# A change to a kernel

A Trainium2 kernel in raw Bass. Each change is traced through the code before it is run; then its result is given, and at the end why.

## The inputs

From the reference program:

~~~python
kernel_name = 'mk_decoder_postln_d1_seqx_r4_85ff9e'
~~~

The reference program's inputs, by name, type and shape:

~~~text
x: float32 [32, 128, 256]
ctx_1024: float32 [32, 128, 256]
L0_attn_W_in: float32 [1024, 256]
L0_attn_W_conv: float32 [512, 1, 4]
L0_attn_b_conv: float32 [512]
L0_attn_W_x: float32 [32, 512]
L0_attn_W_dt: float32 [512, 512]
L0_attn_b_dt: float32 [512]
L0_attn_W_out: float32 [256, 512]
L0_attn_A_log: float32 [512, 16]
L0_attn_D: float32 [512]
L0_xattn_w_q: float32 [256, 256]
L0_xattn_b_q: float32 [256]
L0_xattn_w_k: float32 [256, 256]
L0_xattn_b_k: float32 [256]
L0_xattn_w_v: float32 [256, 256]
L0_xattn_b_v: float32 [256]
L0_xattn_w_o: float32 [256, 256]
L0_xattn_b_o: float32 [256]
L0_ffn_w1: float32 [1024, 256]
L0_ffn_b1: float32 [1024]
L0_ffn_w2: float32 [256, 1024]
L0_ffn_b2: float32 [256]
~~~

## The kernel

This version passes the check below. Parts that the changes do not touch are left out, as marked.

~~~python
import concourse.bass as bass
from concourse import mybir
from contextlib import ExitStack
def decoder_layer(nc, xT_d, x_d, ctxT_d, w_inT_d, w_conv_d, b_conv_d, w_xT_d, w_dtT_d, b_dt_d, w_outT_d,
                  A_log_d, D_d, wq_d, bq_d, wk_d, bk_d, wv_d, bv_d, wo_d, bo_d, w1_d, b1_d, w2_d, b2_d,
                    out_d, x2_d, b_rows_d, wints_d):
    fp32, bf16 = mybir.dt.float32, mybir.dt.bfloat16
    ALU, ACT, AX = mybir.AluOpType, mybir.ActivationFunctionType, mybir.AxisListType
    SEQS, L, DM = x_d.shape
    P = 128
    KM = DM // P
    DI = w_dtT_d.shape[0]
    C = DI // P
    NS = A_log_d.shape[1]
    TAPS = w_conv_d.shape[1]
    B = 4
    TOK = B * L
    TILES = SEQS // B
    H, DH = 16, DM // 16
    HG = 4
    NG = H // HG
    HP = P // DH
    VW = DH + 1
    CT = 32
    FF = w1_d.shape[0]
    FC = FF // P
    PAD = TAPS - 1
    BG = 4
    N_CONSTS_V = 7
    NP = NS // 2
    LN_EPS = 1e-5
    Q_EPS = 1e-8
    BIG = 2.0 ** 60
    MAGIC = 1.5 * 2.0 ** 23
    MASKED = -4.0e9
    ctx = ExitStack()
    with ctx:
        def sb(name, shape, dt=fp32):
            return ctx.enter_context(nc.sbuf_tensor(name, shape, dt))
        def sem(name):
            return ctx.enter_context(nc.semaphore(name))
# ... lines 42 to 44 left out
        w_out = sb("w_out", [P, C, DM])
        w_att = sb("w_att", [P, 4, KM, DM])
# ... lines 47 to 53 left out
        bv = sb("bv", [P, DM])
        bo = sb("bo", [P, DM])
        b1 = sb("b1", [P, FC])
        identf = sb("identf", [P, P])
# ... lines 58 to 66 left out
        xres = sb("xres", [P, B, DM])
# ... lines 68 to 70 left out
        xg = sb("xg", [P, 2, C, 2, TOK])
# ... lines 72 to 76 left out
        x2all = Bb[:, :, :].rearrange("p n t -> p (n t)").rearrange("p (s d) -> p s d", d=DM)
# ... lines 78 to 82 left out
        r1 = xres
# ... lines 84 to 87 left out
        x1 = sb("x1", [P, DM])
        x1b = sb("x1b", [P, 2, DM])
        x1T = sb("x1T", [P, KM, L])
        qT = x1T
# ... lines 92 to 146 left out
        bank = [ctx.enter_context(nc.psum_tensor(f"bank{i}", [P, 512], fp32)) for i in range(8)]
        pb, ob = bank[0], bank[1]
# ... lines 149 to 151 left out
        sbank = [bank[5], bank[6]]
        ab = bank[7]
# ... lines 154 to 160 left out
        b_stored = sem("b_stored")
        b_spread = [sem(f"b_spread{g}") for g in range(NS // BG)]
        kb_in = [sem("kb_in0"), sem("kb_in1")]
        x2_stored = [sem("x2_stored0"), sem("x2_stored1")]
        x2_back = sem("x2_back")
        out_stored = [sem("out_stored0"), sem("out_stored1")]
        consts = sem("consts")
        blocks_zero = sem("blocks_zero")
        consts_v = sem("consts_v")
# ... lines 170 to 175 left out
        kv_full = sem("kv_full")
# ... lines 177 to 201 left out
        r1_done = sem("r1_done")
# ... lines 203 to 211 left out
        q_copied = sem("q_copied")
        s_full = sem("s_full")
        max_done = sem("max_done")
        exp_done = sem("exp_done")
        pt_full = sem("pt_full")
        pt_copied = sem("pt_copied")
        ot_full = sem("ot_full")
        ot_copied = sem("ot_copied")
# ... lines 220 to 225 left out
        r2_done = sem("r2_done")
# ... lines 227 to 259 left out
        class Tile:
            def __init__(self, r, k):
                self.r, self.k = r, k
                self.t = 2 * r + k
                self.half = r + k // 2
                self.slot = k % 2
            def next(self):
                return Tile(self.r, self.k + 1)
            def prev(self):
                return Tile(self.r, self.k - 1)
        def counted(eng, count):
            eng.reg_add(count, count, 1)
# ... lines 272 to 282 stand in the diff
                    first_product(g, f)
            def sequences(g):
                for b in range(B):
                    second_product(g, b)
            chunks(FIRST)
            with eng.Fori(0, (TILES - 2) // 2) as r:
                for k in range(2):
                    chunks(Tile(r, k + 1))
                    sequences(Tile(r, k))
            chunks(LAST)
            sequences(LAST.prev())
# ... lines 294 to 307 stand in the diff
            for chunk, at in enumerate(DT_AT):
# ... lines 309 to 316 stand in the diff
            c, n = divmod(p + LEAD, NS)
            if c < C:
                return t, c, n
            return (t.next(), 0, n) if has_next else None
# ... lines 321 to 326 left out
        WEIGHTS += [(w_att[:, i, :, :], rows(w)) for i, w in enumerate((wq_d, wk_d, wv_d, wo_d))]
# ... lines 328 to 332 left out
        def _(sp):
            def load_xT(f):
                sp.dma_start(xT[:, f.slot, :, :], rows(xT_d)[:, :, bass.ds(f.t * TOK, TOK)]).then_inc(xT_in[f.slot], 16)
            def load_ctx(f):
                sp.dma_start(ctxT[:, :, :], rows(ctxT_d)[:, :, bass.ds(f.t * TOK, TOK)]).then_inc(ctx_in, 16)
            def load_xres(f):
                sp.dma_start(xres[:, :, :], x_d.rearrange("s l d -> l s d")[:, bass.ds(f.t * B, B), :])\
                    .then_inc(xres_in, 16)
            def store_b(f):
# ... lines 342 to 361 stand in the diff
                        sp.dma_start(KB[DH * h:DH * h + DH, b % 2, m, h, :],
                                     kT[DH * h:DH * h + DH, m, b * L:b * L + L]).then_inc(kb_in[b % 2], 16)
            def store_x2(a, b):
# ... lines 365 to 399 stand in the diff
                sp.dma_start(dst, src).then_inc(weights, 16)
            load_ctx(FIRST)
            load_xres(FIRST)
            sp.wait_ge(wq_copied, 8)
            sp.dma_start(wints_d, wq_flat).then_inc(wq_stored, 16)
# ... lines 405 to 435 stand in the diff
                    sp.wait_ge(x3_done, B * g.t + B)
                    sp.dma_start(out_d.rearrange("s l d -> l s d")[:, bass.ds(B * g.t, B), :], x3[k])\
                        .then_inc(out_stored[k], 16)
            for s in range(2):
                sp.wait_ge(out_stored[s], 16 * TILES // 2)
        @block.gpsimd
        def _(pool):
            nc.gpsimd.memset(identf[:, :], 0.0).then_inc(consts, 1)
            nc.gpsimd.memset(mask[:, :, :], 0.0).then_inc(consts, 1)
            pool.wait_ge(consts, 2)
            nc.gpsimd.affine_select(out=identf[:, :], in_=identf[:, :], compare_op=ALU.not_equal, fill=1.0,
                                    base=0, pattern=[[-1, P]], channel_multiplier=1).then_inc(consts, 1)
            nc.gpsimd.affine_select(out=mask[:, :, :], in_=mask[:, :, :], compare_op=ALU.is_ge, fill=MASKED,
                                    base=0, pattern=[[0, HG], [-1, L]], channel_multiplier=1).then_inc(consts, 1)
            pool.wait_ge(consts, 4)
            nc.gpsimd.tensor_copy(identb[:, :], identf[:, :]).then_inc(consts, 1)
            def silu(f, chunk, has_prev):
# ... lines 453 to 455 left out
                nc.gpsimd.tensor_tensor(xg[:, f.slot, chunk, :, :], zz[:, :, :], sg[:, :, :], ALU.mult)\
                    .then_inc(xg_done, 1)
            def dt_x(t, c):
                pool.wait_ge(dt_done, C * t.t + c + 1)
                nc.gpsimd.tensor_tensor(v[:, c % 2, :], dt[:, c % 2, :], xg[:, t.slot, c, 0, :], ALU.mult)\
                    .then_inc(v_done, 1)
            def drive(t, c, n, first=False):
# ... lines 463 to 467 left out
                if not (first and c == 0 and n < 4):
                    pool.wait_ge(scan_done, s - 3)
                nc.gpsimd.tensor_tensor(u[:, n % 4, :], v[:, c % 2, :], Bb[:, n, :], ALU.mult).then_inc(u_done, 1)
# ... lines 471 to 485 stand in the diff
                                silu(t.next(), chunk, has_prev)
                    at = dt_piece(p)
                    if at and at[1] == 5 and (has_next or not at[2]):
                        dt_x(t.next() if at[2] else t, at[0])
            pool.wait_ge(wq_copied, 8)
            pool.wait_ge(wq_stored, 16)
            nc.gpsimd.memset(KB[:, :, :, :, :], 0.0).then_inc(blocks_zero, 1)
            for c in range(C):
                silu(FIRST, c, False)
            dt_x(FIRST, 0)
# ... lines 496 to 503 stand in the diff
            nc.gpsimd.partition_all_reduce(g2, hmax, P, bass.bass_isa.ReduceOp.max).then_inc(g2_done, 1)
            pool.wait_ge(b2q_done, 1)
            pool.wait_ge(x2_back, 16 * TILES)
            with pool.Fori(0, TILES) as g:
                pool.wait_ge(r3_done, B * g)
                nc.gpsimd.tensor_tensor(x2b, x2all[:, bass.ds(B * g, B), :],
                                        b2q.unsqueeze(1).to_broadcast([P, B, DM]), ALU.add).then_inc(x2b_done, 1)
        @block.scalar
        def _(act):
# ... lines 513 to 515 left out
            for i in range(8):
                act.wait_ge(wq_full, i + 1)
                src = bank[4 + i % 4][:, 0:KM * P].bitcast(bf16)
                if i < 4:
                    nc.scalar.copy(w1q[:, :, 2 * i * P:(2 * i + 2) * P], src.rearrange("p (k f) -> p k f", k=KM))\
                        .then_inc(wq_copied, 1)
                else:
                    nc.scalar.copy(w2q[:, 2 * (i - 4):2 * (i - 4) + 2, :], src.rearrange("p (f o) -> p f o", f=2))\
                        .then_inc(wq_copied, 1)
            def front(f, chunk, piece):
                j = C * f.t + chunk
                if piece == 0:
                    act.wait_ge(xp_full, j + 1)
                    act.wait_ge(conv_step, TAPS * j)
                    nc.scalar.copy(pad[:, :, PAD:], fx[:, :].rearrange("p (b l) -> p b l", b=B)).then_inc(x_copied, 1)
                if piece == 1:
                    act.wait_ge(rp_full, j + 1)
                    act.wait_ge(xg_done, j)
                    nc.scalar.copy(zz[:, 1, :], fr[:, :]).then_inc(res_copied, 1)
# ... lines 535 to 543 left out
            def b_copy(f):
                act.wait_ge(bp_full, f.t + 1)
                act.wait_ge(b_stored, 16 * f.t)
                nc.scalar.copy(b_sb[:, :], fx[0:NS, :]).then_inc(b_copied, 1)
# ... lines 548 to 558 left out
            def keys(t, m, has_prev):
                act.wait_ge(kv_full, C * t.t + KM + m + 1)
# ... lines 561 to 565 left out
            def decay(t, c, n, first=False):
# ... lines 567 to 569 left out
                if not (first and c == 0 and n < 4):
# ... lines 571 to 580 left out
            def exps(i, g):
                act.wait_ge(max_done, NG * i + g + 1)
                for h in range(HG):
                    nc.scalar.activation(Pr[:, g % 2, h, :], sbank[g % 2][:, h * L:h * L + L], ACT.Exp,
                                         bias=nmax[:, g % 2, h:h + 1]).then_inc(exp_done, 1)
            def pt_copy(i, g):
                act.wait_ge(pt_full, NG * i + g + 1)
                nc.scalar.copy(PT[:, g % 2, :, :], pb[:, :].rearrange("p (h l) -> p h l", h=HG)).then_inc(pt_copied, 1)
            def ot_copy(i, g):
                act.wait_ge(ot_full, NG * i + g + 1)
# ... lines 591 to 627 stand in the diff
                    if p in KV_AT and KV_AT[p] >= 2:
                        keys(t, KV_AT[p] - 2, has_prev)
                    if p == B_AT and has_next:
                        b_copy(t.next())
                    at = dt_piece(p)
                    if at and (has_next or not at[2]):
                        dt_stage(t.next() if at[2] else t, *at[:2], has_prev or at[2])
            for c in range(C):
                for piece in (0, 1, 5, 7):
                    front(FIRST, c, piece)
            b_copy(FIRST)
            act.wait_ge(consts_v, N_CONSTS_V)
            for piece in (1, 3):
                dt_stage(FIRST, 0, piece, False)
# ... lines 642 to 650 stand in the diff
                               bank[4 + g % 2][:, :].bitcast(bf16).rearrange("p (k t) -> p k t", k=KM))\
                    .then_inc(xqt_copied, 1)
            act.wait_ge(i1_done, 1)
            act.wait_ge(x2_back, 16 * TILES)
            for g in range(TILES):
                if g:
                    act.wait_ge(xq_done, g)
                nc.scalar.activation(xr, x2all[:, B * g:B * g + B, :].rearrange("p s d -> p (s d)"), ACT.Relu,
# ... lines 659 to 661 left out
            xq_copy(TILES - 1)
            act.wait_ge(i2_done, 1)
            def relu_h(g, f):
                i = FC * g.t + f
                act.wait_ge(h_full, i + 1)
                if f >= 2 or g is not FIRST:
                    act.wait_ge(hq_done, i - 1)
                nc.scalar.activation(hr[:, f % 2, :], bank[f % 4][:, :], ACT.Relu, bias=b1h[:, f:f + 1],
# ... lines 670 to 679 left out
        def _(dve):
# ... lines 681 to 692 left out
                ins.then_inc(wq_step, 1)
                dve.wait_ge(wq_step, steps[0])
            nc.vector.memset(eps[:, :], LN_EPS).then_inc(consts_v, 1)
            nc.vector.memset(pad[:, :, 0:PAD], 0.0).then_inc(consts_v, 1)
            nc.vector.memset(mxs[:, B:B + 1], 0.0).then_inc(consts_v, 1)
            nc.vector.memset(Va[:, :, :, :, :], 1.0).then_inc(consts_v, 1)
            nc.vector.memset(dA[:, :, :].rearrange("p s (b l) -> p (s b) l", b=B)[:, :, 0:1], 0.0).then_inc(consts_v, 1)
            dve.wait_ge(weights, ALL_WEIGHTS)
            nc.vector.tensor_scalar(bq[:, :], bq[:, :], float(DH) ** -0.5, None, ALU.mult).then_inc(consts_v, 1)
            dve.wait_ge(consts_a, 1)
            nc.vector.tensor_scalar(A[:, :, :], A[:, :, :], -1.0, None, ALU.mult).then_inc(consts_v, 1)
            for raw, ints, steps_, recip, n_out, wide in ((w1raw, w1i, sw1, rw1, FC, DM), (w2raw, w2i, sw2, rw2, KM, FF)):
# ... lines 705 to 711 left out
            def front(f, chunk, piece):
                j = C * f.t + chunk
                if 1 <= piece <= TAPS:
# ... lines 715 to 721 left out
                    src = pad[:, :, tap:tap + L]
# ... lines 723 to 744 left out
            def values(t, pair, has_prev):
                dve.wait_ge(kv_full, C * t.t + pair + 1)
# ... lines 747 to 772 left out
            def gate(t, c):
                j = C * t.t + c
                dve.wait_ge(sum_done, NP * j + NP)
                nc.vector.scalar_tensor_tensor(y1[:, :], xg[:, t.slot, c, 0, :], Dc[:, c:c + 1], ysum[:, :],
                                               ALU.mult, ALU.add).then_inc(y1_done, 1)
                dve.wait_ge(y1_done, j + 1)
                nc.vector.tensor_tensor(xg[:, t.slot, c, 1, :], y1[:, :], xg[:, t.slot, c, 1, :], ALU.mult)\
                    .then_inc(y_done, 1)
            def residual1(a, b):
# ... lines 782 to 788 stand in the diff
                value = counted(dve, norms[which])
                dve.wait_ge(consts_v, N_CONSTS_V)
                dve.wait_ge(ln_stats[which], value)
                nc.vector.bn_aggr(mv[which][:, :], st[which][:, :]).then_inc(ln_mv[which], 1)
            def normed(which, i, dst, row, done):
                dve.wait_ge(ln_rs[which], i + 1)
                nc.vector.tensor_scalar(dst, row, mv[which][:, 0:1], rs[which][:, :], ALU.subtract, ALU.mult)\
# ... lines 796 to 817 stand in the diff
                    dve.wait_ge(rden_done, i + 1)
# ... lines 819 to 831 stand in the diff
                        dve.wait_ge(x2_stored[b % 2], 16 * (2 * a.t))
                    normed(1, i, x2[:, b % 2, :], r2[:, b % 2, :], x2_done)
                    dve.wait_ge(x2_done, i + 1)
                    nc.vector.tensor_reduce(mxs[:, b:b + 1], x2[:, b % 2, :], AX.X, ALU.max).then_inc(mx_done, 1)
# ... lines 836 to 842 stand in the diff
                    if n % 2 == 0 and n:
                        add_pair(t, c, n // 2 - 1)
                    if n == 0 and (c or has_prev):
# ... lines 846 to 854 stand in the diff
                        for chunk, piece in front_pieces(p):
                            front(t.next(), chunk, piece)
                    at = dt_piece(p)
                    if at and (has_next or not at[2]):
                        dt_stage(t.next() if at[2] else t, *at[:2], has_prev or at[2])
            for c in range(C):
                for piece in (1, 2, 3, 4, 6):
                    front(FIRST, c, piece)
            for piece in (2, 4):
                dt_stage(FIRST, 0, piece, False)
# ... lines 865 to 873 stand in the diff
            link(nc.vector.tensor_scalar(sc1, sw1[:, :], s1, None, ALU.mult))
            link(nc.vector.reciprocal(r8, sc1))
# ... lines 876 to 879 left out
            for o in range(KM):
                ins = nc.vector.tensor_scalar(sw2d[:, o * P:o * P + P], identf[:, :], sw2[:, o:o + 1], None, ALU.mult)
            ins.then_inc(sw2d_done, 1)
            for g in range(TILES):
# ... lines 884 to 889 left out
            with dve.Fori(0, TILES) as g:
                for f in range(FC):
                    dve.wait_ge(hm_full, FC * g + f + 1)
                    nc.vector.tensor_reduce(hm[:, f, bass.ds(g, 1)], bank[f % 4][:, :], AX.X, ALU.max)\
                        .then_inc(hm_done, 1)
            dve.wait_ge(hm_done, FC * TILES)
# ... lines 896 to 922 left out
            def output(g, b):
# ... lines 924 to 928 left out
                nc.vector.tensor_tensor(r3[:, b, :], bank[6 + b % 2][:, 0:DM], sc2, ALU.mult).then_inc(o_scaled, 1)
# ... lines 930 to 934 left out
                dve.wait_ge(consts_v, N_CONSTS_V)
# ... lines 936 to 942 left out
            def output_step(g, b):
# ... lines 944 to 946 left out
                if b == B - 1:
                    rows_out(g, b)
                    dve.wait_ge(out_stored[1 - g.slot], 16 * (g.prev().half + 1))
            ffn_loop(dve, round_h, output_step)
        @block.tensor
        def _(pe):
            mm = nc.tensor.matmul
            pe.wait_ge(consts, 5)
            pe.wait_ge(consts_v, N_CONSTS_V)
# ... lines 956 to 972 left out
            def x_half(f, chunk):
                if chunk == 0:
                    pe.wait_ge(xT_in[f.slot], 16 * (f.half + 1))
# ... lines 976 to 984 left out
            def keys_values(t, i):
                if i == 0:
                    pe.wait_ge(ctx_in, 16 * (t.t + 1))
                if i < 2:
                    for s in range(2):
                        b = 2 * i + s
                        for k in range(KM):
                            ins = mm(fx[:, s * DM:s * DM + DM], ctxT[:, k, b * L:b * L + L], w_att[:, 2, k, :],
                                     start=k == 0, stop=k == KM - 1)
                else:
                    m = i - 2
                    for k in range(KM):
                        ins = mm(fx[:, :], w_att[:, 1, k, m * P:m * P + P], ctxT[:, k, :],
                                 start=k == 0, stop=k == KM - 1)
                ins.then_inc(kv_full, 1)
            def b_proj(f):
                pe.wait_ge(xg_done, C * f.t + C)
                for k in range(C):
                    ins = mm(fx[0:NS, :], w_xb[:, k, :], xg[:, f.slot, k, 0, :], start=k == 0, stop=k == C - 1)
                ins.then_inc(bp_full, 1)
            def dt_proj(t, c):
                for k in range(C):
                    ins = mm(fr[:, :], w_dt[:, k, c * P:c * P + P], xg[:, t.slot, k, 0, :],
                             start=k == 0, stop=k == C - 1)
                ins.then_inc(dtp_full, 1)
            def add_states(t, c, k, has_prev):
# ... lines 1011 to 1013 left out
                    pe.wait_ge(y1_done, C * t.t + c)
                mm(ysum[:, :], identf[:, :], he[:, k % 4, :], start=k == 0, stop=k == NP - 1).then_inc(sum_done, 1)
# ... lines 1016 to 1028 stand in the diff
                if g == 0:
                    pe.wait_ge(q_copied, KM * i + KM)
# ... lines 1031 to 1096 stand in the diff
                    ins.then_inc(wo_full, 1)
            def x_bank_free(t, p, has_next):
                used = [(at, "kv", i) for at, i in KV_AT.items()]
                if has_next:
                    used += [(at, "x", chunk) for chunk, at in enumerate(FRONT_AT)] + [(B_AT, "B", 0)]
                before = sorted(x for x in used if x[0] < p)
                if not before:
                    if t is not FIRST:
# ... lines 1105 to 1107 left out
                if kind == "x":
                    pe.wait_ge(x_copied, C * t.next().t + i + 1)
                elif kind == "kv":
# ... lines 1111 to 1113 left out
            def res_bank_free(t, p, has_next):
                used = [(DT_AT[c], "dt", c) for c in range(1, C)]
                if has_next:
                    used += [(at + 1, "res", chunk) for chunk, at in enumerate(FRONT_AT)]
                before = sorted(x for x in used if x[0] < p)
                _, kind, i = before[-1] if before else (0, "dt", 0)
                if kind == "res":
# ... lines 1121 to 1136 stand in the diff
                                x_bank_free(t, p, has_next)
                                x_half(t.next(), chunk)
                            if piece == 1:
                                res_bank_free(t, p, has_next)
                                res_half(t.next(), chunk)
                    if p in KV_AT:
                        x_bank_free(t, p, has_next)
                        keys_values(t, KV_AT[p])
                    if p == B_AT and has_next:
                        x_bank_free(t, p, has_next)
                        b_proj(t.next())
                    at = dt_piece(p)
                    if at and at[1] == 0 and (has_next or not at[2]):
                        res_bank_free(t, p, has_next)
                        dt_proj(t.next() if at[2] else t, at[0])
            for c in range(C):
                if c:
                    pe.wait_ge(x_copied, c)
                x_half(FIRST, c)
                if c:
                    pe.wait_ge(res_copied, c)
                res_half(FIRST, c)
            pe.wait_ge(x_copied, C)
            b_proj(FIRST)
            pe.wait_ge(res_copied, C)
            dt_proj(FIRST, 0)
# ... lines 1163 to 1171 stand in the diff
                if g >= 2:
                    pe.wait_ge(xqt_copied, g - 1)
                dst = bank[4 + g % 2][:, :].bitcast(bf16).rearrange("p (k t) -> p k t", k=KM)
                for b in range(B):
                    for k in range(KM):
                        ins = nc.tensor.transpose(dst[:, k, b * L:b * L + L], xq[:, b * DM + k * P:b * DM + k * P + P],
                                                  identb[:, :])
                ins.then_inc(xqt_full, 1)
            pe.wait_ge(xqt_copied, TILES)
            mm(bank[5][:, 0:DM], onesf, sw2d, start=True, stop=True).then_inc(sw2_full, 1)
            def products(dst, g, f, full):
                for k in range(KM):
                    ins = mm(dst[:, :], w1q[:, k, f * P:f * P + P], xqT[:, k, bass.ds(g * TOK, TOK)],
                             start=k == 0, stop=k == KM - 1)
                ins.then_inc(full, 1)
            def tile_max(g, first):
                for f in range(FC):
                    if not (first and f < 4):
                        pe.wait_ge(hm_done, FC * g + f - 3)
                    products(bank[f % 4], g, f, hm_full)
            pe.wait_ge(wq_back, 16)
            tile_max(0, True)
            with pe.Fori(1, TILES) as g:
                tile_max(g, False)
            pe.wait_ge(hm_done, FC * TILES)
# ... lines 1197 to 1212 left out
def kernel(x, ctx_1024, L0_attn_W_in, L0_attn_W_conv, L0_attn_b_conv, L0_attn_W_x, L0_attn_W_dt, L0_attn_b_dt,
# ... lines 1214 to 1220 left out
    S, L, D = x.shape
# ... lines 1222 to 1246 left out
~~~

## The check

Each version is built for the chip and then run in the instruction-level simulator with its race detector on. The run must end, and the outputs must be finite and agree with the reference within bounds. A version can fail by a data race, a semaphore race, a deadlock, NaN or inf, wrong values, a read of memory that it has not written, or a refusal by the build. The simulator fills memory that was never written with NaN and refuses most reads of bytes that still belong to an earlier tile.

## Change 1, to the kernel above

~~~diff
--- before.py
+++ after.py
@@ -272,11 +272,13 @@
             return eng.snap(count)
         FIRST, LAST = Tile(0, 0), Tile(TILES // 2 - 1, 1)
         def main_loop(eng, step):
-            step(FIRST, True, False)
-            with eng.Fori(0, (TILES - 2) // 2) as r:
-                for k in (1, 2):
-                    step(Tile(r, k), True, True)
-            step(LAST, False, True)
+            step(FIRST, True, False, False)
+            step(FIRST.next(), True, True, False)
+            with eng.Fori(0, (TILES - 4) // 2) as r:
+                for k in (2, 3):
+                    step(Tile(r, k), True, True, True)
+            step(Tile(TILES // 2 - 1, 0), True, True, True)
+            step(LAST, False, True, True)
         def ffn_loop(eng, first_product, second_product):
             def chunks(g):
                 for f in range(FC):
@@ -294,14 +296,15 @@
             sequences(LAST)
         SLOTS = C * NS
         LEAD = 2
-        FRONT_AT = (0, 12, 24, 32)
+        FRONT_AT = (9, 18, 26, 34)
         FRONT_PIECES = 9
-        KV_AT = {2: 0, 18: 1, 44: 2, 46: 3}
-        DT_AT = (51, 7, 19, 34)
+        KV_AT = {1: 0, 16: 1, 46: 2, 48: 3}
+        DT_AT = (51, 2, 21, 36)
         DT_PIECES = 6
-        B_AT = 42
-        ATT_AT = (3, 14, 26, 37)
-        ATT_PIECES = 27
+        B_AT = 44
+        ATT_AT = (3, 19, 35, 51)
+        ATT_PIECES = 37
+        WOUT_AT = (1, 3, 4, 5)
         def front_pieces(p):
             return [(chunk, p - at) for chunk, at in enumerate(FRONT_AT) if 0 <= p - at < FRONT_PIECES]
         def dt_piece(p):
@@ -309,8 +312,18 @@
                 if 0 <= p - at < DT_PIECES:
                     return chunk, p - at, chunk == 0
             return None
-        def att_pieces(p):
-            return [(b, p - at) for b, at in enumerate(ATT_AT) if 0 <= p - at < ATT_PIECES]
+        def att_pieces(t, p, has_prev, has_tail):
+            found = []
+            if has_tail:
+                found += [(t.prev().prev(), b, p + SLOTS - at) for b, at in enumerate(ATT_AT)]
+            if has_prev:
+                found += [(t.prev(), b, p - at) for b, at in enumerate(ATT_AT)]
+            return [x for x in found if 0 <= x[2] < ATT_PIECES]
+        def last_att_pieces():
+            for p in range(ATT_AT[-1] + ATT_PIECES):
+                yield from att_pieces(LAST.next(), p, True, p < SLOTS)
+        def is_first(a):
+            return isinstance(a.t, int) and a.t == 0
         def chunk_before(t, c):
             return (t, c - 1) if c else (t.prev(), C - 1)
         def ahead(t, p, has_next):
@@ -342,20 +355,21 @@
                 sp.wait_ge(b_copied, f.t + 1)
                 sp.dma_start(b_rows_d[bass.ds(f.t, 1), :, :].rearrange("a n t -> (a n) t"), b_sb[:, :])\
                     .then_inc(b_stored, 16)
-                sp.wait_ge(b_stored, 16 * (f.t + 1))
             def spread_b(f, g, first):
+                if g == 0:
+                    sp.wait_ge(b_stored, 16 * (f.t + 1))
                 if not first:
                     sp.wait_ge(u_done, NS * (C * f.t - 1) + BG * (g + 1))
                 sp.dma_start(Bb[:, BG * g:BG * g + BG, :],
                              b_rows_d[bass.ds(f.t, 1), BG * g:BG * g + BG, :].rearrange("a n t -> (a n) t")
                              .partition_broadcast(P)).then_inc(b_spread[g], 16)
-            def key_blocks(a, b, first=False):
+            def key_blocks(a, b):
                 if b == 0:
                     sp.wait_ge(wq_stored, 16)
                     sp.wait_ge(kv_copied, C * a.t + C)
-                    if first:
-                        sp.wait_ge(blocks_zero, 1)
-                if b >= 2 or not first:
+                if b == 0 and is_first(a):
+                    sp.wait_ge(blocks_zero, 1)
+                else:
                     sp.wait_ge(s_full, NG * (B * a.t + b - 1))
                 for m in range(KM):
                     for h in range(HP):
@@ -365,35 +379,36 @@
                 sp.wait_ge(x2_done, B * a.t + b + 1)
                 sp.dma_start(x2_d[bass.ds(B * a.t + b, 1), :, :].rearrange("a l d -> (a l) d"), x2[:, b % 2, :])\
                     .then_inc(x2_stored[b % 2], 16)
-            def step(t, has_next, has_prev, load=True):
-                a = t.prev()
-                if load:
+            def step(t, has_next, has_prev, has_tail):
+                if not isinstance(t.t, int) or t.t + 2 < TILES:
                     if has_prev:
                         sp.wait_ge(b_copied, t.t + 1)
                     load_xT(t.next().next())
                 if has_prev:
+                    a = t.prev()
+                    key_blocks(a, 1)
+                    if has_tail:
+                        store_x2(a.prev(), 2)
                     key_blocks(a, 2)
+                    if has_tail:
+                        store_x2(a.prev(), 3)
+                    key_blocks(a, 3)
                     store_x2(a, 0)
-                    key_blocks(a, 3)
+                if has_next:
+                    store_b(t.next())
+                    sp.wait_ge(kv_full, C * t.t + C)
+                    load_ctx(t.next())
+                    spread_b(t.next(), 0, False)
+                key_blocks(t, 0)
+                if has_next:
+                    spread_b(t.next(), 1, False)
+                if has_prev:
+                    store_x2(a, 1)
                     sp.wait_ge(x1_done, B * t.t)
                     load_xres(t)
-                    store_x2(a, 1)
-                if has_next:
-                    sp.wait_ge(kv_full, C * t.t + C)
-                    load_ctx(t.next())
-                    store_b(t.next())
-                    spread_b(t.next(), 0, False)
-                    spread_b(t.next(), 1, False)
-                key_blocks(t, 0, not has_prev)
-                if has_prev:
-                    store_x2(a, 2)
                 if has_next:
                     spread_b(t.next(), 2, False)
-                key_blocks(t, 1, not has_prev)
-                if has_next:
                     spread_b(t.next(), 3, False)
-                if has_prev:
-                    store_x2(a, 3)
             load_xT(FIRST)
             load_xT(FIRST.next())
             for dst, src in WEIGHTS:
@@ -405,31 +420,29 @@
             store_b(FIRST)
             for g in range(NS // BG):
                 spread_b(FIRST, g, True)
-            step(FIRST, True, False)
-            with sp.Fori(0, (TILES - 4) // 2) as r:
-                for k in (1, 2):
-                    step(Tile(r, k), True, True)
-            step(Tile(TILES // 2 - 2, 1), True, True)
-            step(Tile(TILES // 2 - 2, 2), True, True, load=False)
-            step(LAST, False, True, load=False)
+            main_loop(sp, step)
+            def x2_from_dram(first, last):
+                for slot in range(2):
+                    sp.wait_ge(x2_stored[slot], 16 * B * last // 2)
+                for g in range(first, last):
+                    sp.dma_start(x2all[:, B * g:B * g + B, :],
+                                 x2_d.rearrange("s l d -> l s d")[:, B * g:B * g + B, :]).then_inc(x2_back, 16)
             sp.wait_ge(u_done, NS * C * TILES)
             sp.dma_start(b2, b2_d.partition_broadcast(P)).then_inc(b2_in, 16)
-            for s in range(2):
-                sp.wait_ge(x2_stored[s], 16 * (SEQS - B) // 2)
-            for g in range(TILES - 1):
-                sp.dma_start(x2all[:, B * g:B * g + B, :],
-                             x2_d.rearrange("s l d -> l s d")[:, B * g:B * g + B, :]).then_inc(x2_back, 16)
-            for b in range(2, B):
-                key_blocks(LAST, b)
-                store_x2(LAST, b - 2)
-            for b in range(2, B):
-                store_x2(LAST, b)
+            x2_from_dram(0, TILES - 2)
+            key_blocks(LAST, 1)
+            store_x2(LAST.prev(), 2)
+            key_blocks(LAST, 2)
+            store_x2(LAST.prev(), 3)
+            x2_from_dram(TILES - 2, TILES - 1)
+            key_blocks(LAST, 3)
+            store_x2(LAST, 0)
+            store_x2(LAST, 1)
             sp.wait_ge(s_full, NG * SEQS)
             sp.dma_start(wq_flat, wints_d).then_inc(wq_back, 16)
-            for s in range(2):
-                sp.wait_ge(x2_stored[s], 16 * SEQS // 2)
-            sp.dma_start(x2all[:, SEQS - B:, :], x2_d.rearrange("s l d -> l s d")[:, SEQS - B:, :])\
-                .then_inc(x2_back, 16)
+            store_x2(LAST, 2)
+            store_x2(LAST, 3)
+            x2_from_dram(TILES - 1, TILES)
             with sp.Fori(0, TILES // 2) as r:
                 for k in range(2):
                     g = Tile(r, k)
@@ -471,15 +484,14 @@
             def x1_bias(a, b):
                 pool.wait_ge(x1_done, B * a.t + b + 1)
                 nc.gpsimd.tensor_tensor(x1b[:, b % 2, :], x1[:, :], bo[:, :], ALU.add).then_inc(x1b_done, 1)
-            def step(t, has_next, has_prev):
+            def step(t, has_next, has_prev, has_tail):
                 for p in range(SLOTS):
                     at = ahead(t, p, has_next)
                     if at:
                         drive(*at, first=not has_prev and at[0] is t)
-                    if has_prev:
-                        for b, piece in att_pieces(p):
-                            if piece == 5:
-                                x1_bias(t.prev(), b)
+                    for a, b, piece in att_pieces(t, p, has_prev, has_tail):
+                        if piece == 6:
+                            x1_bias(a, b)
                     if has_next:
                         for chunk, piece in front_pieces(p):
                             if piece == 8:
@@ -496,8 +508,9 @@
             for n in range(LEAD):
                 drive(FIRST, 0, n, first=True)
             main_loop(pool, step)
-            for b in range(B):
-                x1_bias(LAST, b)
+            for a, b, piece in last_att_pieces():
+                if piece == 6:
+                    x1_bias(a, b)
             pool.wait_ge(run_max, TILES)
             nc.gpsimd.partition_all_reduce(g1, mxs[:, B:B + 1], P, bass.bass_isa.ReduceOp.max).then_inc(g1_done, 1)
             pool.wait_ge(hmax_done, 1)
@@ -591,37 +604,37 @@
                 nc.scalar.copy(OTs[:, g, :], ob[:, 0:L]).then_inc(ot_copied, 1)
             def attention(a, b, n):
                 i = B * a.t + b
-                if n == 3:
+                if n == 4:
                     norm(0, i)
-                if n == 6:
+                if n == 7:
                     act.wait_ge(x1T_full, i + 1)
-                    nc.scalar.copy(x1T[:, :, :], pb[:, 0:KM * L].rearrange("p (k l) -> p k l", k=KM))\
+                    nc.scalar.copy(x1T[:, :, :], ab[:, 0:KM * L].rearrange("p (k l) -> p k l", k=KM))\
                         .then_inc(x1T_copied, 1)
-                if n == 8:
+                if n == 9:
                     act.wait_ge(q_full, i + 1)
                     for m in range(KM):
-                        nc.scalar.activation(qT[:, m, :], ob[:, m * L:m * L + L], ACT.Identity,
+                        nc.scalar.activation(qT[:, m, :], ab[:, m * L:m * L + L], ACT.Identity,
                                              bias=bq[:, m:m + 1], scale=float(DH) ** -0.5).then_inc(q_copied, 1)
-                if 15 <= n < 15 + NG:
-                    ot_copy(i, n - 15)
-                if 13 <= n < 13 + NG:
-                    pt_copy(i, n - 13)
-                if 11 <= n < 11 + NG:
-                    exps(i, n - 11)
-                if n == 22:
+                for g in range(NG):
+                    if n == 12 + 2 * g:
+                        exps(i, g)
+                    if n == 15 + 2 * g:
+                        pt_copy(i, g)
+                    if n == 18 + 2 * g:
+                        ot_copy(i, g)
+                if n == 30:
                     act.wait_ge(ont_full, i + 1)
                     nc.scalar.copy(OnT, ab[:, 0:KM * L].rearrange("p (k l) -> p k l", k=KM))\
                         .then_inc(ont_copied, 1)
-                if n == 25:
+                if n == 34:
                     norm(1, i)
-            def step(t, has_next, has_prev):
+            def step(t, has_next, has_prev, has_tail):
                 for p in range(SLOTS):
                     at = ahead(t, p, has_next)
                     if at:
                         decay(*at, first=not has_prev and at[0] is t)
-                    if has_prev:
-                        for b, piece in att_pieces(p):
-                            attention(t.prev(), b, piece)
+                    for at in att_pieces(t, p, has_prev, has_tail):
+                        attention(*at)
                     if has_next:
                         for chunk, piece in front_pieces(p):
                             front(t.next(), chunk, piece)
@@ -642,9 +655,8 @@
             for n in range(LEAD):
                 decay(FIRST, 0, n, first=True)
             main_loop(act, step)
-            for p in range(SLOTS):
-                for b, piece in att_pieces(p):
-                    attention(LAST, b, piece)
+            for at in last_att_pieces():
+                attention(*at)
             def xq_copy(g):
                 act.wait_ge(xqt_full, g + 1)
                 nc.scalar.copy(xqT[:, :, g * TOK:g * TOK + TOK],
@@ -782,7 +794,7 @@
                 dve.wait_ge(wout_full, B * a.t + b + 1)
                 if b == 0:
                     dve.wait_ge(xres_in, 16 * (a.t + 1))
-                nc.vector.tensor_tensor(r1[:, b, :], bank[b % 2][:, 0:DM], xres[:, b, :],
+                nc.vector.tensor_tensor(r1[:, b, :], sbank[b % 2][:, 0:DM], xres[:, b, :],
                                         ALU.add).then_inc(r1_done, 1)
             def norm(which, row):
                 nc.vector.bn_stats(st[which][:, :], row).then_inc(ln_stats[which], 1)
@@ -796,22 +808,22 @@
                     .then_inc(done, 1)
             def attention(a, b, n):
                 i = B * a.t + b
-                if 1 <= n <= B and b == 0:
-                    residual1(a, n - 1)
-                if n == 2:
+                if b == 0 and n - 1 in WOUT_AT:
+                    residual1(a, WOUT_AT.index(n - 1))
+                if n == 3:
                     if b == 0:
-                        dve.wait_ge(r1_done, B * a.t + 2)
+                        dve.wait_ge(r1_done, B * a.t + 1)
                     norm(0, r1[:, b, :])
-                if n == 4:
-                    if b:
+                if n == 5:
+                    if b or not is_first(a):
                         dve.wait_ge(x1b_done, i)
                     normed(0, i, x1[:, :], r1[:, b, :], x1_done)
-                if 10 <= n < 10 + NG:
-                    g = n - 10
+                if n in (11, 13, 15, 17):
+                    g = (n - 11) // 2
                     dve.wait_ge(s_full, NG * i + g + 1)
                     nc.vector.tensor_reduce(nmax[:, g % 2, :], sbank[g % 2][:, :].rearrange("p (h l) -> p h l", h=HG),
                                             AX.X, ALU.max, negate=True).then_inc(max_done, 1)
-                if n == 20:
+                if n == 28:
                     dve.wait_ge(oq_full, i + 1)
                     heads = ab[:, :].rearrange("p (h w) -> p h w", h=H)
                     nc.vector.reciprocal(rden[:, :].unsqueeze(2), heads[:, :, DH:DH + 1]).then_inc(rden_done, 1)
@@ -819,13 +831,13 @@
                     nc.vector.tensor_tensor(On.rearrange("p (h d) -> p h d", h=H), heads[:, :, 0:DH],
                                             rden[:, :].unsqueeze(2).to_broadcast([P, H, DH]), ALU.mult)\
                         .then_inc(on_done, 1)
-                if n == 24:
+                if n == 33:
                     dve.wait_ge(wo_full, i + 1)
                     dve.wait_ge(x1b_done, i + 1)
                     nc.vector.tensor_tensor(r2[:, b % 2, :], ab[:, 0:DM], x1b[:, b % 2, :], ALU.add).then_inc(r2_done, 1)
                     dve.wait_ge(r2_done, i + 1)
                     norm(1, r2[:, b % 2, :])
-                if n == 26:
+                if n == 36:
                     if b >= 2:
                         dve.wait_ge(x2_stored[b % 2], 16 * (2 * a.t + b // 2))
                     else:
@@ -836,7 +848,7 @@
                     if b == B - 1:
                         dve.wait_ge(mx_done, i + 1)
                         nc.vector.tensor_reduce(mxs[:, B:B + 1], mxs[:, :], AX.X, ALU.max).then_inc(run_max, 1)
-            def step(t, has_next, has_prev):
+            def step(t, has_next, has_prev, has_tail):
                 for p in range(SLOTS):
                     c, n = divmod(p, NS)
                     scan(t, c, n, has_prev)
@@ -846,9 +858,8 @@
                         add_pair(*chunk_before(t, c), NP - 1)
                     if n == 2 and (c or has_prev):
                         gate(*chunk_before(t, c))
-                    if has_prev:
-                        for b, piece in att_pieces(p):
-                            attention(t.prev(), b, piece)
+                    for at in att_pieces(t, p, has_prev, has_tail):
+                        attention(*at)
                     if p in KV_AT and KV_AT[p] < 2:
                         values(t, KV_AT[p], has_prev)
                     if has_next:
@@ -865,9 +876,8 @@
             main_loop(dve, step)
             add_pair(LAST, C - 1, NP - 1)
             gate(LAST, C - 1)
-            for p in range(SLOTS):
-                for b, piece in att_pieces(p):
-                    attention(LAST, b, piece)
+            for at in last_att_pieces():
+                attention(*at)
             dve.wait_ge(g1_done, 1)
             link(nc.vector.tensor_scalar(s1, g1, Q_EPS, 1.0 / 255.0, ALU.max, ALU.mult))
             nc.vector.reciprocal(i1, s1).then_inc(i1_done, 1)
@@ -1016,13 +1026,12 @@
             def out_proj(a, b):
                 if b == 0:
                     pe.wait_ge(y_done, C * a.t + C)
-                    pe.wait_ge(pt_copied, NG * B * a.t)
-                elif b == 1:
-                    pe.wait_ge(ot_copied, NG * B * a.t)
-                else:
+                if b < 2 and not is_first(a):
+                    pe.wait_ge(exp_done, HG * (NG * B * a.t + b - 1))
+                if b >= 2:
                     pe.wait_ge(r1_done, B * a.t + b - 1)
                 for k in range(C):
-                    ins = mm(bank[b % 2][:, 0:DM], xg[:, a.slot, k, 1, b * L:b * L + L],
+                    ins = mm(sbank[b % 2][:, 0:DM], xg[:, a.slot, k, 1, b * L:b * L + L],
                              w_out[:, k, :], start=k == 0, stop=k == C - 1)
                 ins.then_inc(wout_full, 1)
             def scores(b, i, half_i, g):
@@ -1031,66 +1040,64 @@
                     pe.wait_ge(kb_in[b % 2], 16 * H * half_i)
                 if g >= 2:
                     pe.wait_ge(exp_done, HG * (NG * i + g - 1))
+                elif b == 0:
+                    pe.wait_ge(r1_done, i + 3 + g)
                 m, half = g // 2, g % 2
                 mm(sbank[g % 2][:, :], qT[:, m, :], KB[:, b % 2, m, HG * half:HG * half + HG, :], start=True, stop=False)
                 mm(sbank[g % 2][:, :], identb[:, :], mask[:, :, :], start=False, stop=True).then_inc(s_full, 1)
             def transpose_exps(i, g):
                 pe.wait_ge(exp_done, HG * (NG * i + g + 1))
-                if g:
-                    pe.wait_ge(pt_copied, NG * i + g)
+                pe.wait_ge(pt_copied, NG * i + g)
                 for h in range(HG):
                     ins = nc.tensor.transpose(pb[:, h * L:h * L + L], Pr[:, g % 2, h, :], identf[:, :])
                 ins.then_inc(pt_full, 1)
             def weigh_values(a, b, i, g):
                 pe.wait_ge(pt_copied, NG * i + g + 1)
-                if g:
-                    pe.wait_ge(ot_copied, NG * i + g)
+                pe.wait_ge(ot_copied, NG * i + g)
                 for h in range(HG):
                     ins = mm(ob[CT * h:CT * h + VW, 0:L], Va[:, a.slot, b, HG * g + h, :], PT[:, g % 2, h, :],
                              start=True, stop=True)
                 ins.then_inc(ot_full, 1)
             def attention(a, b, n):
                 i = B * a.t + b
-                if n < B and b == 0:
-                    out_proj(a, n)
-                if n == 5:
+                if b == 0 and n in WOUT_AT:
+                    out_proj(a, WOUT_AT.index(n))
+                if n == 6:
                     pe.wait_ge(x1_done, i + 1)
-                    if b == 0:
-                        pe.wait_ge(r1_done, B * a.t + 3)
-                    else:
-                        pe.wait_ge(pt_copied, NG * i)
+                    if b or not is_first(a):
+                        pe.wait_ge(r2_done, i - 1)
                     for k in range(KM):
-                        ins = nc.tensor.transpose(pb[:, k * L:k * L + L], x1[:, k * P:k * P + P], identf[:, :])
+                        ins = nc.tensor.transpose(ab[:, k * L:k * L + L], x1[:, k * P:k * P + P], identf[:, :])
                     ins.then_inc(x1T_full, 1)
-                if n == 7:
+                if n == 8:
                     pe.wait_ge(x1T_copied, i + 1)
-                    if b:
-                        pe.wait_ge(ot_copied, NG * i)
-                    else:
-                        pe.wait_ge(r1_done, B * a.t + B)
                     for m in range(KM):
                         for k in range(KM):
-                            ins = mm(ob[:, m * L:m * L + L], w_att[:, 0, k, m * P:m * P + P], x1T[:, k, :],
+                            ins = mm(ab[:, m * L:m * L + L], w_att[:, 0, k, m * P:m * P + P], x1T[:, k, :],
                                      start=k == 0, stop=k == KM - 1)
                     ins.then_inc(q_full, 1)
-                if 14 <= n < 14 + NG:
-                    weigh_values(a, b, i, n - 14)
-                if 12 <= n < 12 + NG:
-                    transpose_exps(i, n - 12)
-                if 9 <= n < 9 + NG:
-                    scores(b, i, 2 * a.t + b // 2 + 1, n - 9)
-                if n == 19:
+                for g in range(NG):
+                    if n == 17 + 2 * g:
+                        weigh_values(a, b, i, g)
+                    if n == 14 + 2 * g:
+                        transpose_exps(i, g)
+                    if n == 10 + 2 * g:
+                        scores(b, i, 2 * a.t + b // 2 + 1, g)
+                if n == 26:
                     pe.wait_ge(ot_copied, NG * i + NG)
-                    pe.wait_ge(r2_done, i)
+                    if b < B - 1 or not (isinstance(a.t, int) and a.t == TILES - 1):
+                        pe.wait_ge(q_copied, KM * (i + 2))
+                    else:
+                        pe.wait_ge(r2_done, i)
                     for g in range(NG):
                         ins = nc.tensor.transpose(ab[:, g * L:g * L + L], OTs[:, g, :], identf[:, :])
                     ins.then_inc(oq_full, 1)
-                if n == 21:
+                if n == 29:
                     pe.wait_ge(on_done, i + 1)
                     for k in range(KM):
                         ins = nc.tensor.transpose(ab[:, k * L:k * L + L], On[:, k * P:k * P + P], identf[:, :])
                     ins.then_inc(ont_full, 1)
-                if n == 23:
+                if n == 32:
                     pe.wait_ge(ont_copied, i + 1)
                     for k in range(KM):
                         ins = mm(ab[:, 0:DM], OnT[:, k, :], w_att[:, 3, k, :], start=k == 0, stop=k == KM - 1)
@@ -1121,16 +1128,15 @@
                     pe.wait_ge(res_copied, C * t.next().t + i + 1)
                 else:
                     pe.wait_ge(dt_done, C * t.t + i + 1)
-            def step(t, has_next, has_prev):
+            def step(t, has_next, has_prev, has_tail):
                 for p in range(SLOTS):
                     c, n = divmod(p, NS)
                     if n % 2 and n > 1:
                         add_states(t, c, n // 2 - 1, has_prev)
                     if n == 1 and (c or has_prev):
                         add_states(*chunk_before(t, c), NP - 1, True)
-                    if has_prev:
-                        for b, piece in att_pieces(p):
-                            attention(t.prev(), b, piece)
+                    for at in att_pieces(t, p, has_prev, has_tail):
+                        attention(*at)
                     if has_next:
                         for chunk, piece in front_pieces(p):
                             if piece == 0:
@@ -1163,9 +1169,8 @@
             pe.wait_ge(b_copied, 1)
             main_loop(pe, step)
             add_states(LAST, C - 1, NP - 1, True)
-            for p in range(SLOTS):
-                for b, piece in att_pieces(p):
-                    attention(LAST, b, piece)
+            for at in last_att_pieces():
+                attention(*at)
             pe.wait_ge(sw2d_done, 2)
             for g in range(TILES):
                 pe.wait_ge(xq_done, g + 1)
~~~

### Trace

1. Hunks in order.
- `main_loop`: steps 0 and 1 peeled, a loop over k=2,3, then the last two tiles; new flag `has_tail`.
- Schedule tables: `FRONT_AT`, `KV_AT`, `DT_AT`, `B_AT`, `ATT_AT`, 37 pieces, `WOUT_AT`. `att_pieces` returns (tile, b, piece); `last_att_pieces` and `is_first` are new.
- SP: `b_stored` wait moved into `spread_b`; `key_blocks`, `store_x2`, `load_xres` reordered; x2 read back in three parts.
- Pool: `x1_bias` at piece 6, also in the tail.
- ACT: x1T and q copied from `ab`; exps, pt, ot two slots apart.
- DVE: residual from `sbank`; new pieces, an `x1b_done` condition.
- PE: `out_proj` into `sbank`; x1T and q into `ab`; `scores`, transposes and `oq` waits changed.

2. Sizes. `x2all` views `Bb`; the four-entry tables give C=4, `KV_AT` gives KM=2. With NS=16, which the earlier 37+27=64 fits, SLOTS=64. With L=128, NG=4, H=16 and DM=256, `Bb` holds 16*512/256=32 rows, so TILES=8. The loop runs r=0,1 giving t=2,3,4,5; `Tile(3,0)` is 6 and LAST is 7. `Tile(3,0).prev()` has k=-1: slot 1, half 2, t=5. `Tile(3,0).prev().prev()` has slot 0, half 2, t=4. Each tile is visited once.

3. Attention coverage. Starts 3,19,35,51 with 37 pieces end at 39,55,71,87. The tail gives b=2 pieces 29..36 at p=0..7 and b=3 pieces 13..36 at p=0..23; b=0 and 1 give 61 and 45 or more, filtered out. Sequences follow 16 slots apart, 51 to 67 included. `last_att_pieces` runs p to 87 with tile 6's tail and tile 7. No piece is lost or doubled.

4. Does `is_first` misjudge tile 0 when its number is a register? Its uses are b==0 (PE out_proj, DVE n==5, key_blocks) and x1T at n=6. Tile 0 reaches these only as `FIRST` or `FIRST.next().prev()`, both integers. In the r=0 tail it is dynamic, but only pieces 13 and above occur. Closed.

5. `sbank`. Scores of the previous tile's b=3 fall at p=61,63,1,3; their exps at p=63,1,3,5. `out_proj(a,0)` at p=4 waits `exp_done >= HG*(NG*B*a.t-1)`, the third group, which is bank 0's last reader; b=1 at p=6 waits the fourth. b=2 and 3 wait residuals 0 and 1. Scores g=0,1 of b=0 wait `r1_done >= i+3+g`, residuals 2 and 3. For b>0, PE has already waited the exps in `transpose_exps` of the previous sequence (n=20, its p before the next n=10). Each reader is waited for, so no bank collision arises.

6. `ab`. For sequence i: x1T at 6, q at 8, oq 26, ont 29, wo 32, DVE read 33. Sequence i+1's x1T and q lie at i's 22 and 24, their copies at 23 and 25. oq waits `q_copied >= KM*(i+2)`, which is i+1's q, issued by PE two slots earlier. x1T of i waits `r2_done >= i-1`, meaning r2 of i-2 is done; that sits at i's slot 1. q waits `x1T_copied`. For tile 7 b=3, `a.t == TILES-1` holds as an integer, so the absent sequence 32 is not awaited. Tile 6's b=3 awaits tile 7's b=0, which the final loop issues at p=11. No cycle.

7. Exps chain. At n=14 PE's g loop does transpose 0 before scores 2, so `s_full` for g=2 follows the last read of `Pr[:,0]`; the Trainium skill (TensorE) states matmuls complete in program order, and the transpose is such an instruction. exps 2 follows max 2, which follows `s_full`. `PT` is rewritten by copy g+2 after transpose g+2 (18+2g), behind weigh g (17+2g). `nmax[g%2]` is rewritten after `s_full`, for which PE waited `exp_done` of g-2. PE n=20 needs `pt_copied` from ACT n=19, which needs PE n=18: forward only. Closed.

8. x1, x1b, r1. `norm(0)` at n=3 waits `r1_done >= 4a+1` after residual 0 at n=2. For b=1 (p=22) is residual 1 known complete to DVE? DVE waited `s_full` of b=0, g=1 at p=16, and PE waited `r1_done` i+4 before it. `x1` is rewritten after `x1b_done >= i`, and PE's transpose of the old x1 precedes `s_full` already awaited by DVE. `x1b[b%2]` of i+2 waits `x1_done` from i's slot 37, after DVE waited `r2_done` at 33. `load_xres(t)` waits `x1_done >= 4t`. Ordered.

9. `Va` has two slots by tile parity, while tile t-2's b=3 is weighed until p=10 of step t. Does `values(t, ...)` overwrite it? Pair 0 at p=1 holds b=0,1, long since weighed. Pair 1 at p=16 holds b=2,3 and waits `kv_full`, whose matmul follows the weighings on PE. The rest of `values` is left out; what is printed orders the write. Whether an omitted wait there counts all of tile t-2 cannot be read.

10. x1T/qT. Scores read `qT` until n=16; the next x1T copy is at i's 23, after PE's x1T transpose. Closed. `On`, `OnT` and their storage are defined in omitted lines; their uses at 28..32 lie before the next ot_copy at 34.

11. Front banks. `fx` use: 1,9,16,18,26,34,44,46,48; `x_bank_free` sorts by slot. `fr`: 2,10,19,21,27,35,36,51; at p=2 the default waits `dt_done >= C*t+1`. ACT's res copy 3 at 35 needs `xg_done` of chunk 2, pool slot 34; PE 36 needs it. dt chunks finish by 7,26,41,56, before decay needs them at 14,30,46,62. `b_proj` at 44 needs the silu at 42. `xg` slot of tile t-1 is last read by out_proj at p=8, and the next silu into it is at 17; that silu's wait is omitted.

12. SP order in step t: key_blocks(a,1) needs p=3, x2 store 2 p=7, key 2 p=19, store 3 p=23, key 3 p=35, store 0 p=39, store_b 44, kv 48, spread 0 about 50, key(t,0) 51, spread 1 about 53, store 1 55, load_xres 56, spreads 2 and 3 about 57 and 61. Monotone. keys at 46 need the blocks of b=3 issued at 35. Spread 0 is needed by pool at 62. `wait_ge(b_stored, ...)` at g==0 precedes all four spreads. `load_xT` runs for t=0..5, loading 2..7.

13. `key_blocks` reuse: b waits `s_full >= NG*(4a+b-1)`, the scores of b-2. At b=1 of tile 0 that is 0, and `blocks_zero` was awaited for b=0. Each `kb_in` parity has one set in flight, since the next waits scores that waited the last.

14. End. `x2_from_dram(0,6)` waits 16*12 on both slots, and tile 5's stores 2,3 were issued in step LAST. Tile 6's store 0 was issued only after DVE's x2 wait for 16*12, so partial DMA counts cannot meet it. The 6..7 part waits 16*14 after all tile 6 stores; the last waits 16*16. `u_done` for all tiles precedes overwriting `Bb`. x2 slots: b=2 waits 16*(2a+1), whose store is issued at p=39. `x2_back` reaches 16*8. `wq_flat` is restored after all scores.

15. Weighing: no fault found. The riskiest new access is the x1T/q use of `ab` amid the previous sequence's output stages, closed by `pe.wait_ge(q_copied, KM * (i + 2))` and `pe.wait_ge(r2_done, i - 1)`. Residual doubt lies in omitted waits of `values`, `silu` and `dt_stage`. The forecast is a pass.

Verdict before the run: it passes the check (chance of passing: 81 in 100).

### Result

The version read memory that it had not written, or went out of bounds.

~~~text
RuntimeError: Attempt to read data for psum tensor bank1 (id: 2) accessed memory that's partially uninitialized
~~~

## Trying a fix

The message names PSUM tensor `bank1`, which `pb, ob = bank[0], bank[1]` makes `ob`. `ot_copy` reads `ob[:, 0:L]`, all 128 partitions. `weigh_values` writes only `ob[CT * h:CT * h + VW, 0:L]`: with CT=32 and VW=DH+1=17, partitions 17 to 31 of every quadrant stay untouched. Before the change `out_proj` for odd b and the q products filled `ob` on all partitions. The change moves them to `sbank[b % 2]` and `ab`, so the first `ot_copy` meets bytes nobody wrote. The repair tried here initialises `ob[:, 0:L]` once, before the first weighing. A memset counted in `consts_v` suits, since PE and ACT already await `N_CONSTS_V`. `pb`, `ab` and `sbank` readers are covered by full-partition writes.

~~~diff
--- before.py
+++ after.py
@@ -27,5 +27,5 @@
     PAD = TAPS - 1
     BG = 4
-    N_CONSTS_V = 7
+    N_CONSTS_V = 8
     NP = NS // 2
     LN_EPS = 1e-5
@@ -714,4 +714,5 @@
             dve.wait_ge(consts_a, 1)
             nc.vector.tensor_scalar(A[:, :, :], A[:, :, :], -1.0, None, ALU.mult).then_inc(consts_v, 1)
+            nc.vector.memset(ob[:, 0:L], 0.0).then_inc(consts_v, 1)
             for raw, ints, steps_, recip, n_out, wide in ((w1raw, w1i, sw1, rw1, FC, DM), (w2raw, w2i, sw2, rw2, KM, FF)):
                 wstep(nc.vector.tensor_reduce(steps_[:, :], raw, AX.X, ALU.max, apply_absolute_value=True))
~~~

The zeros stay in the unweighed rows, because each weighing overwrites only its own 17 partitions, and their transposed columns are never read by `heads[:, :, 0:DH + 1]`-wide uses. Seven printed increments of `consts_v` become eight, matching the constant, and the new one comes last, so earlier counts keep their meaning. PE waits before any matmul. The remaining risk is a literal count in an omitted line, or a later ordering fault in `values` or `silu` that this stop hid. Chance of passing: 77 in 100.

The patched version passed the check.

The run confirms that zeroing `ob[:, 0:L]` removes the unwritten read; the patched version was not run on a chip. It cures the fault and keeps the change's new bank assignment whole, giving up one start-up memset that PE now awaits. The run did not test an early place against a late one: the memset could stand beside the other `consts_v` memsets. "its own 17 partitions" holds for each head's matmul; one weighing covers 68.

## Why change 1 failed

The deciding rule comes from the check: no read may include PSUM bytes that nothing has written. Before the change, full-height writes by the q product and by `out_proj` for odd b protected the copy, although the weighing itself never filled the rows between heads.

On a chip those rows hold whatever was left in that bank, or 0.0 in the first kernel of a fresh NRT process, per the Trainium skill (PSUM). A stale NaN might spread through the transpose against `identf`. Harm is unclear, not run.

The trace in hindsight. No step visited `ob` as the attention output. Step 1 recorded that `out_proj` and q moved "into `sbank`" and "into `ab`", but did not list what `bank[0]` and `bank[1]` lost. Steps 5 and 6 examined only the destination banks, for reuse hazards. Step 7 followed "weigh g (17+2g)" for `PT` and stopped before its output.

It was silently assumed that a bank read after its matmul is fully written. The removed diff lines show the full-height writers that had made this true. `pb` survives the same move, because `transpose_exps` fills all its 512 columns on all partitions.

Step 15 is the false step: "no fault found" and the forecast of a pass did not hold. It placed the residual doubt in omitted waits, while the fault stood in the printed lines of `weigh_values` and `ot_copy`. It also called the `ab` reuse the riskiest access. The waits it quotes, and those recounted in steps 5 and 6, answer ordering, not initialisation. The patched version needed no change to any of them.

To carry over. When a change moves a writer out of a shared PSUM bank, compare the remaining writers' partitions and columns with every remaining read of the old bank, because the moved writer may have been the one that initialised the gaps.
